# A change to a kernel

A Trainium2 kernel in raw Bass. Each change is traced through the code before it is run; then its result is given, and at the end why.

## The inputs

From the reference program:

~~~python
kernel_name = 'mk_metaformer_d4_conv_nchw128_r4_93643e'
~~~

The reference program's inputs, by name, type and shape:

~~~text
x: float32 [8, 32, 16, 16]
L0_conv_Wq: float32 [32, 32]
L0_conv_bq: float32 [32]
L0_conv_Wk: float32 [32, 32]
L0_conv_bk: float32 [32]
L0_conv_Wv: float32 [32, 32]
L0_conv_bv: float32 [32]
L0_ffn_router_w: float32 [32, 8]
L0_ffn_router_b: float32 [8]
L0_ffn_expert_w: float32 [8, 32, 32]
L0_ffn_expert_b: float32 [8, 32]
L1_conv_W: float32 [32, 32, 3, 3]
L1_ffn_gate_w: float32 [16, 32]
L1_ffn_gate_b: float32 [16]
L1_ffn_weight1: float32 [16, 33, 128]
L1_ffn_weight2: float32 [16, 129, 32]
L2_conv_Wv: float32 [32, 32]
L2_conv_bv: float32 [32]
L2_conv_Wom: float32 [32, 108]
L2_conv_bom: float32 [108]
L2_conv_Wo: float32 [32, 32]
L2_conv_gamma: float32 [32]
L2_conv_beta: float32 [32]
L2_conv_Wc: float32 [32, 32]
L2_ffn_router_w: float32 [32, 8]
L2_ffn_router_b: float32 [8]
L2_ffn_expert_w: float32 [8, 32, 32]
L2_ffn_expert_b: float32 [8, 32]
L3_conv_Wk: float32 [32, 32]
L3_conv_bk: float32 [32]
L3_conv_Wq: float32 [32, 32]
L3_conv_bq: float32 [32]
L3_conv_Wv: float32 [32, 32]
L3_conv_bv: float32 [32]
L3_conv_Wu: float32 [32, 32]
L3_conv_bu: float32 [32]
L3_conv_pos_enc: float32 [4, 3969]
L3_ffn_gate_w: float32 [16, 32]
L3_ffn_gate_b: float32 [16]
L3_ffn_weight1: float32 [16, 33, 128]
L3_ffn_weight2: float32 [16, 129, 32]
~~~

## The kernel

This version passes the check below. Parts that the changes do not touch are left out, as marked.

~~~python
import concourse.bass as bass
from concourse import mybir
from contextlib import ExitStack
B, C, HH, WW = 8, 32, 16, 16
NPIX = HH * WW
P = 128
B4 = P // C
NBH = B // B4
NT = B * NPIX // P
F = NT * C
E8 = 8
E16, HID = 16, 128
HEADS, HC = 4, 8
G, CG, K9 = 4, 8, 9
NA, NR = 2, 9
GP = G // 2
PADW = HH + 2
KG = K9 * G
COLS = 2 * CG * NR
HYN = KG * NR
TRIO = 3 * GP * COLS
PRN = 3 * TRIO
IMQ = 6
VALS = 2 * B4 * CG
VALUE_ROWS = (0, 5, NR)
VALUE_PIECES = len(VALUE_ROWS)
PIECES = ((0, 0), (0, 1), (0, 2), (1, 0), (1, 1))
LAST_PIECES = ((0, 0), (0, 1), (1, 0), (1, 1), (0, 2), (1, 2))
ROWS_AFTER = {(0, 1): (0, 1), (1, 1): (1, 2), (1, 2): (2, 3), (2, 0): (3, 4), (2, 1): (4, 5), (2, 2): (5, 6), (3, 0): (6, 7),
# ... lines 30 to 35 stand in the diff
NEAR = 12 * WW
TURNED_BY_ACT = 2
NORM_BANKS = ((0, 7), (0, 3), (0, 1), (0, 5), (5, 3), (0, 5), (0, 1), (0, 5))
FAR = 2.0 ** 100
FILL_BN = (6, 6)
FILL_LAST = 1
FILL_TAIL, FILL_HATS = 12, 2
# ... lines 43 to 56 left out
def distance_jobs():
    act, one, two = [], [], []
# ... lines 59 to 78 left out
    at, out = 0, {}
    for name, n in spec:
        out[name] = at
        at += n
    return out, at
HEAD = 128 + 4
# ... lines 85 to 91 stand in the diff
WB_SPEC = [("r0", 32), ("rb0", E8), ("ew0", 256), ("eb0", 512),
           ("lw", 72), ("wf", 288), ("w3", 3 * C),
           ("gw0", 256), ("gb0", P), ("w10", E16 * HID), ("w20", E16 * C), ("b20", E16)]
WB, NWB = columns(WB_SPEC)
WC_SPEC = [("om", B4 * 3 * KG), ("bom", 3 * KG), ("val", G * VALS), ("bval", VALS), ("wo", 128), ("wo4", 128),
           ("gamma", 1), ("beta", 1), ("wc", 128),
           ("r1", 32), ("rb1", E8), ("ew1", 256), ("eb1", 512)]
WC, NWC = columns(WC_SPEC)
# ... lines 100 to 102 left out
WD, NWD = columns(WD_SPEC)
def metaformer(nc, x_in, cst_in, wa_in, wb_in, wc_in, wd_in, out):
    fp32 = mybir.dt.float32
    ALU, ACT, AX = mybir.AluOpType, mybir.ActivationFunctionType, mybir.AxisListType
    with ExitStack() as ctx:
# ... lines 108 to 112 left out
        def view(t, col, dims, p0=0, n=P):
            if isinstance(t, tuple):
                t, first = t
                col = first + col
            if isinstance(t, Bank):
                t, col = psum, t.at + col
            w = t.shape[1]
            return bass.AP(t, p0 * w + col, [[w, n]] + [list(d) for d in dims])
        sem = lambda name: ctx.enter_context(nc.semaphore(name))
# ... lines 122 to 124 left out
        cst, wa, wb, wc, wd = sb("cst", NCST), sb("wa", NWA), sb("wb", max(NWB, 2 * PRN)), sb("wc", NWC), sb("wd", NWD)
# ... lines 126 to 128 left out
        mx, nm, rs, den, e0 = (sb(n, 64) for n in ("mx", "nm", "rs", "den", "e0"))
# ... lines 130 to 133 left out
        RINGS = sb("RINGS", 18 * F)
        PTS, SM, YG = (RINGS, 0), (RINGS, TURNED * 512), (RINGS, 2 * TURNED * 512)
        PR, EXB = (RINGS, 0), (RINGS, 8 * 512)
# ... lines 137 to 142 left out
        HB, HT, PA = (QC, 0), (QC, F), (QC, 2 * F)
        OC = sb("OC", P, C)
        OB = sb("OB", B * C)
        c1, c2 = sb("c1", 4), sb("c2", 4)
        base = sb("base", 2 * 3 * KG)
        OM = sb("OM", 3 * B * 2 * KG)
        LX, LY, MM = ((OM, t * B * 2 * KG) for t in range(3))
# ... lines 150 to 156 stand in the diff
        def prd(i, half):
            return (wb if i % 2 else PRD, half * PRN)
        KC, YV = (PRD, 0), (PRD, F)
        K0 = (YC, 0)
        XR, XS = (PRD, 0), (PRD, XRN)
        DVE_RING = ((RINGS, 0), (RINGS, SLOT), (wd, 0))
        ACT_RING = ((RINGS, 2 * SLOT), (RINGS, 3 * SLOT), (wd, SLOT))
        psum = ctx.enter_context(nc.psum_tensor("bank", [P, 8 * 512], fp32))
        class Bank:
            def __init__(self, i):
                self.at = 512 * i
            def __getitem__(self, key):
                rows, cols = key
                first = cols.start or 0
                return psum[rows, self.at + first:self.at + (512 if cols.stop is None else cols.stop)]
        bank = [Bank(i) for i in range(8)]
# ... lines 173 to 178 left out
        NORM_SRC = (twice(bank[4]), None, moe_out, halves_out, twice(bank[7]), halves_out, moe_out, twice(bank[2]))
        def cv(name, n, c=0, p0=0, np_=P):
            return cst[p0:p0 + np_, CST[name] + c:CST[name] + c + n]
        ident = cv("ident", 128)
        head_s = sem("head_loaded")
        x_in_s, cst_s, wa_s, wb_s, wc_s, wd_s, out_s = (
            sem(n) for n in ("x_loaded", "cst_loaded", "wa_loaded", "wb_loaded", "wc_loaded", "wd_loaded", "stored"))
        dve_chain, pool_set, km_clear = sem("dve_chain"), sem("pool_set"), sem("km_clear")
        x_turned, xt_kept, bu_added = sem("x_turned"), sem("xt_kept"), sem("bu_added")
        centred, sq_made = sem("centred"), sem("sq_made")
        var_ready, sd_ready, xn_ready, xn_turned, xnc_ready = (
            sem(n) for n in ("var_ready", "sd_ready", "xn_ready", "xn_turned", "xnc_ready"))
        q_done, k_done, v_done, qc_ready, k0_ready, vt_ready, bqh_ready = (
            sem(n) for n in ("q_done", "k_done", "v_done", "qc_ready", "k0_ready", "vt_ready", "bqh_ready"))
        scored, nm_ready, p_ready, pt_done, pts_ready, pts_by_act, av_done = (
            sem(n) for n in ("scored", "nm_ready", "p_ready", "pt_done", "pts_ready", "pts_by_act", "av_done"))
        vz_clear, vz_ready = sem("vz_clear"), sem("vz_ready")
        yg_ready, yg_turned = sem("yg_ready"), sem("yg_turned")
        kc_ready, vm_ready, scored3, nm3_ready, p3_ready, pt3_done, pts3_dve, pts3_act = (
            sem(n) for n in ("kc_ready", "vm_ready", "scored3", "nm3_ready", "p3_ready", "pt3_done", "pts3_dve", "pts3_act"))
        av3_done, yv_ready, yv_turned = (sem(n) for n in ("av3_done", "yv_ready", "yv_turned"))
        pad_asked, pad_ready = sem("pad_asked"), sem("pad_ready")
        att_ready, att_turned, attc_ready, u_done = (
            sem(n) for n in ("att_ready", "att_turned", "attc_ready", "u_done"))
        routed, gate_ready, ex_ready, expert_done, expert_kept, weighed = (
            sem(n) for n in ("routed", "gate_ready", "ex_ready", "expert_done", "expert_kept", "weighed"))
        second_ready, ratio_ready, shares_ready = sem("second_ready"), sem("ratio_ready"), sem("shares_ready")
        halved, last_halved, mixed_done = sem("halved"), sem("last_halved"), sem("mixed_done")
        pa_set, h_turned, ht_ready = sem("pa_set"), sem("h_turned"), sem("ht_ready")
        gw_ready, gw_turned, gwt_ready = (sem(n) for n in ("gw_ready", "gw_turned", "gwt_ready"))
        xr_act, xr_dve, xs_loaded, linear_done, squared, l2_done, d2_ready, l2_ready, lo_ready, lo_turned = (
            sem(n) for n in ("xr_act", "xr_dve", "xs_loaded", "linear_done", "squared", "l2_done", "d2_ready", "l2_ready",
                             "lo_ready", "lo_turned"))
        d_ready, d_used, a_ready, a_used = (
            sem(n) for n in ("d_ready", "d_used", "a_ready", "a_used"))
        ec_logits, ec_twice, ec_max, ec_exp, g_ready, g_turned, gt_ready, pooled, pa_ready = (
            sem(n) for n in ("ec_logits", "ec_twice", "ec_max", "ec_exp", "g_ready", "g_turned", "gt_ready", "pooled", "pa_ready"))
# ... lines 216 to 227 stand in the diff
            sem(n) for n in ("smp_ready", "smp_turned", "sc_ready", "mean_done", "mean_ready", "sum_ready", "sum_done", "cen_ready",
                             "sq_ready", "sq_done", "bn_ready", "dc_ready"))
        bsd_ready, yc_ready, wc_done = (sem(n) for n in ("bsd_ready", "yc_ready", "wc_done"))
        fin_turned, fin_dve, fin_act = sem("fin_turned"), sem("fin_dve"), sem("fin_act")
        block = ctx.enter_context(nc.Block())
# ... lines 233 to 244 left out
        def after(eng, s, value):
            if not isinstance(value, int) or value > 0:
                eng.wait_ge(s, value)
        @block.sync
        def _(sp):
# ... lines 250 to 252 left out
            sp.dma_start(cst[:, HEAD:], cst_in[:, HEAD:]).then_inc(cst_s, 16)
            sp.dma_start(wa[:, :], wa_in).then_inc(wa_s, 16)
            sp.dma_start(wb[:, 0:NWB], wb_in).then_inc(wb_s, 16)
            sp.dma_start(wc[:, :], wc_in).then_inc(wc_s, 16)
# ... lines 257 to 261 left out
            sp.wait_ge(lo_ready, NBH)
# ... lines 263 to 269 left out
        def _(pool):
            def ones_row(turn):
                pool.memset(view(PA, 0, [[1, F]], n=C), 0.0).then_inc(pa_set, 1)
                pool.wait_ge(pa_set, 2 * turn + 1)
                pool.memset(view(PA, 0, [[1, F]], C, 1), 1.0).then_inc(pa_set, 1)
            pool.memset(VZ[:, :], 0.0).then_inc(vz_clear, 1)
            pool.memset(view(XR, 0, [[1, XRN]]), 0.0).then_inc(pool_set, 1)
            ones_row(0)
            pool.wait_ge(pa_set, 2)
            pool.memset(LXA[:, :], 0.0).then_inc(lxa_clear, 1)
# ... lines 280 to 286 stand in the diff
                                             view(cst, CST["yg"], [[0, 3], [0, 3 * G], [1, NR]]), ALU.subtract)
# ... lines 288 to 297 stand in the diff
                first, second = (view(prd(i, half), t * TRIO, [[1, TRIO]]) for t in range(2))
                pool.tensor_tensor(second, second, first, ALU.add).then_inc(paired, 1)
            def last(turn, b, half):
                i = B * turn + b
                pool.wait_ge(prod_used, IMQ * i + 5 + half)
# ... lines 303 to 305 left out
                pool.tensor_tensor(second, second, third, ALU.add).then_inc(paired, 1)
            def top2(turn):
                by_e = view(S1, 0, [[E8, NT], [1, E8]])
                pool.wait_ge(ratio_ready, turn + 1)
                pool.tensor_tensor(sd[:, :], EX[:, 0:NT], mean[:, :], ALU.mult).then_inc(shares_ready, 1)
                pool.tensor_tensor(by_e, by_e, view(mean, 0, [[1, NT], [0, E8]]), ALU.mult).then_inc(shares_ready, 1)
                for s in range(ON_POOL):
                    pool.wait_ge(weighed, turn * 8 + s + 1)
                    first, last = (view(PR, s * 512 + o, [[256, 2], [1, 128]]) for o in (0, 128))
                    pool.tensor_tensor(first, first, last, ALU.add).then_inc(halved, 1)
# ... lines 316 to 325 stand in the diff
                    pairs(turn, b, 0)
                    if b + 1 < B:
                        masked(turn, b + 1)
                    pairs(turn, b, 1)
                    last(turn, b, 0)
                    last(turn, b, 1)
            pool.wait_ge(prod_done, 2 * B * 6)
            pool.memset(view(VM, 0, [[1, HEADS * F]]), 0.0).then_inc(km_clear, 1)
# ... lines 334 to 337 left out
        def _(act):
# ... lines 339 to 342 left out
            def deviations(n, eps):
# ... lines 344 to 348 left out
                for bh in range(NBH):
                    act.wait_ge(var_ready, NBH * n + bh + 1)
                    act.activation(sd[:, 8 * bh:8 * bh + 8], var[:, 8 * bh:8 * bh + 8], ACT.Sqrt, scale=1.0 / C,
                                   bias=cv(eps, 1)).then_inc(sd_ready, 1)
                if NORM_SRC[n] is not None:
                    for bh in range(NBH):
                        bk, at = NORM_SRC[n][bh]
                        ins = act.activation(XT[:, bh * NPIX:(bh + 1) * NPIX], bk[:, at:at + NPIX], ACT.Copy)
                    ins.then_inc(xt_kept, 1)
            def norm(n, eps, then=None):
                deviations(n, eps)
                for bh in range(NBH):
                    act.wait_ge(xn_turned, turned(n, bh))
                    act.activation(XNC[:, bh * NPIX:(bh + 1) * NPIX], bank[NORM_BANKS[n][bh]][:, 0:NPIX],
                                   ACT.Copy).then_inc(xnc_ready, 1)
                if then is not None:
                    table(then)
            def queries0(bh):
                act.wait_ge(q_done, bh + 1)
                act.activation(QC[:, bh * NPIX:(bh + 1) * NPIX], (bank[1], bank[6])[bh][:, 0:NPIX], ACT.Identity,
                               bias=wa[:, WA["bq0"]:WA["bq0"] + 1]).then_inc(qc_ready, 1)
            def attend():
                for s in range(B):
# ... lines 372 to 384 left out
                    for j in range(2):
                        u, at = 2 * s + j, s * 512 + j * NEAR
                        ins = act.activation(view(SM, at, [[1, NEAR]]), view(SM, at, [[1, NEAR]]), ACT.Exp, scale=-1.0,
                                             bias=nm[:, u:u + 1], accum_out=rs[:, u:u + 1])
# ... lines 389 to 408 left out
            def expert_choice(turn):
# ... lines 410 to 420 left out
                act.activation(view(HB, 0, [[1, F]]), bank[4][:, :], ACT.Gelu).then_inc(h_ready, 1)
                act.wait_ge(h_turned, turn + 1)
                act.activation(view(HT, 0, [[1, F]]), bank[0][:, :], ACT.Copy).then_inc(ht_ready, 1)
            act.dma_start(cst[:, 0:HEAD], cst_in[:, 0:HEAD]).then_inc(head_s, 16)
# ... lines 425 to 439 left out
            for bh in range(NBH):
                act.wait_ge(xn_turned, NBH * 2 + 2 * bh + 1)
                spread_out(lambda o, i: act.activation(o, i, ACT.Copy), bh, 0).then_inc(xr_act, 1)
# ... lines 443 to 455 left out
            act.activation(D2[:, :], D2[:, :], ACT.Sqrt).then_inc(l2_ready, 1)
            norm(3, "eps5", then=ACT.Exp)
            expert_choice(0)
            norm(4, "eps6")
# ... lines 460 to 467 stand in the diff
                    ins = act.activation(view(HY, B4 * 2 * HYN + r, [[HYN, 2 * B4], [NR, 3], [3 * NR, 3 * G]]),
                                         view(LY, B4 * 2 * KG, [[KG, 2 * B4], [3 * G, 3], [1, 3 * G]]), ACT.Abs, scale=-1.0,
                                         bias=cv("yg", 1, r))
                ins.then_inc(hy_apart, 1)
            def rows_hat(i):
                turn, b = divmod(i, B)
                hy = view(HY, b * 2 * HYN, [[1, 2 * HYN]])
                if b < B4:
                    act.wait_ge(dy_ready, B4 * turn + b + 1)
                    act.activation(hy, hy, ACT.Abs).then_inc(hy_abs, 1)
                    act.wait_ge(hy_abs, B4 * turn + b + 1)
                else:
                    act.wait_ge(hy_apart, len(ROWS_AFTER) * (turn + 1))
                act.activation(hy, hy, ACT.Relu, scale=-1.0, bias=cv("one", 1)).then_inc(hy_ready, 1)
            def hats(i, t):
                if i > 1:
# ... lines 484 to 513 stand in the diff
                            points_out(i + 1)
                        if (b, t) in ROWS_AFTER:
                            rows_apart(turn, ROWS_AFTER[b, t])
                    if b == 0:
                        rows_hat(i + 1)
                for bh in range(NBH):
                    act.wait_ge(smp_turned, NBH * turn + bh + 1)
                    act.activation(YC[:, bh * NPIX:(bh + 1) * NPIX], bank[7 - bh][:, 0:NPIX], ACT.Copy).then_inc(sc_ready, 1)
# ... lines 522 to 528 left out
                act.activation(c2[:, 1:2], bank[2][:, 0:1], ACT.Sqrt, bias=cv("eps5", 1)).then_inc(bsd_ready, 1)
                act.wait_ge(bn_ready, turn + 1)
                if turn == 0:
                    for bh in range(NBH):
                        act.activation(YC[:, bh * NPIX:(bh + 1) * NPIX], ACC[:, bh * NPIX:(bh + 1) * NPIX], ACT.Relu,
                                       scale=c1[:, 2:3], bias=wc[:, WC["beta"]:WC["beta"] + 1]).then_inc(dc_ready, 1)
            act.wait_ge(wc_s, 16)
# ... lines 536 to 542 left out
            def heads(h):
                act.activation(QC[:, h * F:(h + 1) * F], bank[7][:, :], ACT.Identity, scale=cv("hm", 1, h),
                               bias=bqh[:, h:h + 1]).then_inc(qc_ready, 1)
            def probabilities(s):
                act.wait_ge(nm3_ready, s + 1)
                for j in range(2):
                    u, at = 2 * s + j, s % 6 * 512 + j * 256
                    ins = act.activation(view(SM3, at, [[1, 256]]), view(SM3, at, [[1, 256]]), ACT.Exp, scale=-1.0,
                                         bias=nm[:, u:u + 1], accum_out=rs[:, u:u + 1])
# ... lines 552 to 579 left out
        def _(dve):
            links = [0]
            def link(ins):
                links[0] += 1
                ins.then_inc(dve_chain, 1)
                dve.wait_ge(dve_chain, links[0])
# ... lines 586 to 589 left out
            def norm(n, sums=None, first=0, step=1):
# ... lines 591 to 594 left out
                one = lambda t, bh: t[:, bh * half:(bh + 1) * half]
# ... lines 596 to 640 left out
            def top2(turn):
                by_e = lambda t: view(t, 0, [[E8, NT], [1, E8]])
                one = lambda t: view(t, 0, [[1, NT], [0, E8]])
                keys = view(cst, CST["keys"], [[0, NT], [1, E8]])
# ... lines 645 to 676 left out
                for s in range(ON_POOL, NT // 2):
                    dve.wait_ge(weighed, turn * 8 + s + 1)
                    first, last = (view(PR, s * 512 + o, [[256, 2], [1, 128]]) for o in (0, 128))
# ... lines 680 to 756 left out
            for bh in range(NBH):
                acc, l1, l2 = (view(t, bh * at, [[step, HH], [1, WW]]) for t, at, step in
                               ((ACC, NPIX, WW), (bank[2], WW, 2 * WW), (D2, WW, 2 * WW)))
                link(dve.scalar_tensor_tensor(acc, l1, wsd[:, 0:1], l2, ALU.subtract, ALU.subtract))
                dve.scalar_tensor_tensor(acc, acc, -1.0, l2, ALU.mult, ALU.subtract).then_inc(lo_ready, 1)
            norm(3, lo_turned, 1)
            expert_choice(0, wb, {"b2": WB["b20"]})
            dve.wait_ge(wc_s, 16)
            dve.tensor_tensor(view(base, 0, [[3 * KG, 2], [1, 3 * KG]]), view(cst, CST["geo"], [[3 * KG, 2], [1, 3 * KG]]),
# ... lines 766 to 816 stand in the diff
                after(dve, smp_ready, i - 1)
                dve.wait_ge(prod_done, q + 1)
                dve.tensor_tensor(view(prd(i, half), t * TRIO, [[3 * COLS, GP], [6 * NR, CG], [1, 6 * NR]]),
                                  view(bank[q % 2 * 2], 0, [[512, GP], [6 * NR, CG], [1, 6 * NR]]),
                                  view(HY, (i % B * 2 + half) * HYN + t * 3 * G * NR, [[6 * NR, GP], [0, CG], [1, 6 * NR]]),
                                  ALU.mult).then_inc(prod_used, 1)
            def sums(i, half, part):
# ... lines 824 to 841 left out
                dve.wait_ge(prod_used, IMQ * i + 5 + half)
                dve.wait_ge(paired, 4 * i + 1 + half)
                dve.tensor_reduce(view(SMT, at + c, [[1, C // 4]]),
                                  view(prd(i, half), TRIO + c * 3 * NR, [[3 * NR, C // 4], [TRIO, 2], [1, 3 * NR]]), AX.XY,
                                  ALU.add)
# ... lines 847 to 858 stand in the diff
                        sample(i, *divmod(u, 2))
                        if b and u < len(PIECES):
                            sums(i - 1, *PIECES[u])
                        elif b == B - 1:
                            sums(i, *LAST_PIECES[0])
                        if b in (2, 3) and u == 2:
                            value_piece(turn, b - 2)
                for piece in LAST_PIECES[1:]:
# ... lines 867 to 870 left out
                dve.tensor_scalar(c1[:, 0:1], bank[3][:, 0:1], -1.0, None, ALU.mult).then_inc(mean_ready, 1)
                dve.wait_ge(mean_ready, turn + 1)
                for bh in range(NBH):
                    dve.wait_ge(sq_ready, NBH * turn + bh + 1)
                    dve.tensor_scalar(ACC[:, bh * NPIX:(bh + 1) * NPIX], bank[4 - 4 * bh][:, 0:NPIX], c1[:, 0:1],
                                      wc[:, WC["gamma"]:WC["gamma"] + 1], ALU.add, ALU.mult).then_inc(cen_ready, 1)
# ... lines 877 to 882 left out
            for bh in range(NBH):
                half = lambda t: t[:, bh * NPIX:(bh + 1) * NPIX]
                link(dve.tensor_scalar(half(ACC), half(ACC), c1[:, 2:3], wc[:, WC["beta"]:WC["beta"] + 1], ALU.mult, ALU.add))
                dve.tensor_tensor(half(YC), half(ACC), half(XNC), ALU.add).then_inc(yc_ready, 1)
# ... lines 887 to 893 left out
            dve.tensor_scalar(view(KC, 0, [[1, F]]), bank[6][:, :], wd[:, WD["bk1"]:WD["bk1"] + 1], None, ALU.add).then_inc(kc_ready, 1)
# ... lines 895 to 897 left out
            dve.tensor_tensor(view(VM, 0, [[F + HC, HEADS], [C, NT], [1, HC]]), by_head(bank[5], 0, C),
                              by_head(wd, WD["bv1"], 0), ALU.add).then_inc(vm_ready, 1)
            dve.wait_ge(xt_kept, 6)
# ... lines 901 to 938 left out
        def _(pe):
# ... lines 940 to 943 left out
            def keep_warm(bk, count):
                for _ in range(count):
                    pe.matmul(bk[:, 0:P], ident, ident, start=True, stop=True)
# ... lines 947 to 957 left out
            def w_(t, at, n=P, p0=0, np_=P):
                return t[p0:p0 + np_, at:at + n]
# ... lines 960 to 968 left out
            def attend():
# ... lines 970 to 995 left out
                def values(bh):
                    pe.wait_ge(pts_ready, 3 + 4 * bh)
                    pe.wait_ge(pts_by_act, 1)
                    pe.wait_ge(vz_ready, 2)
                    for j in range(2):
                        for own in (True, False):
                            for b4 in range(B4):
                                ins = pe.matmul(values_bank[bh][C * b4:C * b4 + C, j * P:(j + 1) * P],
                                                view(VT if own else VZ, ((2 * bh + j) * B4 + b4) * C, [[1, C]]),
                                                view(PTS, (B4 * bh + b4) * 512 + (2 * j if own else 1) * P, [[1, P]]),
                                                start=own, stop=not own, skip_group_check=True)
                    ins.then_inc(av_done, 1)
# ... lines 1008 to 1030 left out
            def top2(turn, w, at, nx):
                ones = view(cst, CST["one"], [[0, P]], n=1)
                pe.matmul(bank[1][:, 0:P], ones, view(w, at["rb"], [[0, NT], [1, E8]], n=1), start=True, stop=False,
                          skip_group_check=True)
# ... lines 1035 to 1059 left out
                for bh in range(NBH):
                    pe.matmul(moe_out[bh][0][:, 0:NPIX], GT[:, 0:P], w_(w, at["eb"] + bh * NPIX, NPIX), start=False, stop=False,
                              skip_group_check=True)
# ... lines 1063 to 1079 left out
            def expert_choice(turn, w, at, nx):
# ... lines 1081 to 1111 left out
                for e in range(E16):
                    q, j = divmod(e, 4)
                    ins = pe.matmul(bank[4][C * j:C * (j + 1), q * HID:(q + 1) * HID], view(PA, e * C, [[1, C]], n=C + 1),
                                    w[0:C + 1, at["w1"] + e * HID:at["w1"] + (e + 1) * HID], start=True, stop=True,
                                    skip_group_check=True)
# ... lines 1117 to 1133 left out
                if turn:
                    for bh in range(NBH):
                        pe.matmul(bank[(7, 6)[bh]][:, 0:NPIX], OB[:, bh * P:(bh + 1) * P], GX[:, :], start=False, stop=True,
                                  skip_group_check=True).then_inc(fin_turned, 1)
# ... lines 1138 to 1158 left out
            for bh in range(NBH):
                pe.wait_ge(xn_ready, NBH * 2 + bh + 1)
                for pair in range(2):
                    for j in range(2):
                        for half in range(2):
                            t = 8 * bh + 4 * half + 2 * pair + j
                            for copy in range(4):
                                ins = pe.matmul(view(bank[(0, 1, 3, 4)[2 * bh + pair]], j * NPIX + half * P, [[1, P]],
                                                     C * copy, C), XN[:, t * C:(t + 1) * C], ident, start=True, stop=True,
                                                skip_group_check=True)
# ... lines 1169 to 1201 left out
            pe.wait_ge(xt_kept, 2)
            for bh in range(NBH):
                residual(halves_out[bh][0], 0, bh * NPIX, NPIX)
            for bh in range(NBH):
                pe.wait_ge(lo_ready, bh + 1)
                for half in range(2):
                    g = 2 * bh + half
                    ins = pe.matmul(halves_out[bh][0][:, half * P:(half + 1) * P], ACC[:, g * P:(g + 1) * P], ident,
                                    start=False, stop=True, skip_group_check=True)
                ins.then_inc(lo_turned, 1)
            gate_bias(wb, WB["gb0"])
            norm(3)
            expert_choice(0, wb, {"gw": WB["gw0"], "w1": WB["w10"], "w2": WB["w20"]}, 3)
            def based():
                pe.wait_ge(base_ready, 1)
                pe.matmul(bank[4][:, 0:6 * KG], ident, base[:, :], start=True, stop=False, skip_group_check=True)
# ... lines 1218 to 1223 stand in the diff
            def turn_points(turn, b):
                i = B * turn + b
                pe.wait_ge(lxa_ready, pointed(turn, b))
# ... lines 1227 to 1239 stand in the diff
            def products(turn, n):
                b, (t, half) = n // IMQ, divmod(n % IMQ, 2)
                i, q = B * turn + b, IMQ * B * turn + n
# ... lines 1243 to 1250 stand in the diff
                for k3 in range(3):
                    for gp in range(GP):
                        ins = pe.matmul(view(bank[q % 2 * 2 + gp], k3 * NR, [[3 * NR, 2 * CG], [1, NR]]),
                                        view(HX, b % 2 * HXN + (3 * t + k3) * NPIX + half * P, [[1, P]], 64 * gp, 64),
                                        view(VB, b * COLS, [[NR, 2 * CG], [1, NR]], 64 * gp, 64),
                                        start=True, stop=True, skip_group_check=True)
                ins.then_inc(prod_done, 1)
            def deform(turn, src):
# ... lines 1259 to 1265 stand in the diff
                    for r in range(first, end):
                        at = VALS * (r - first if bh else r)
                        for g in range(G):
                            ins = pe.matmul(view(bk, at, [[1, VALS]], 32 * g, 32),
                                            view(XW, (bh * NR + r) * NA * WW, [[1, NA * WW]]),
                                            w_(wc, WC["val"] + VALS * g, VALS), start=True, stop=True, skip_group_check=True)
                    return ins
                for half in range(2):
# ... lines 1274 to 1289 stand in the diff
                values_at = {2 * IMQ + 1: 0, 3 * IMQ + 1: 1}
                points_at = {0: 1}
                points_at.update({IMQ * b - 8: b for b in range(2, B)})
                for n in range(IMQ * B):
                    products(turn, n)
                    if n >= IMQ * (B - 1):
                        keep_warm(bank[7], FILL_LAST)
# ... lines 1297 to 1300 left out
                    if n in values_at:
                        piece = values_at[n]
                        pe.wait_ge(lxt_ready, B * turn + piece + 4)
                        values(1, bank[7], *VALUE_ROWS[piece:piece + 2]).then_inc(val_done, 1)
# ... lines 1305 to 1325 left out
                pe.matmul(bank[3][:, 0:1], w_(wc, WC["wo4"]), c1[:, 1:2], start=True, stop=True).then_inc(mean_done, 1)
                mixed(1)
                keep_warm(bank[5], FILL_BN[0])
                for bh in range(NBH):
                    pe.wait_ge(sq_ready, NBH * turn + bh + 1)
                    ins = pe.matmul(bank[2][:, 0:1], cv("avg", P), c2[:, 3 * bh:3 * bh + 1], start=(bh == 0), stop=bool(bh),
                                    skip_group_check=True)
# ... lines 1333 to 1438 left out
def _constants(np):
    c = np.zeros((P, NCST), np.float32)
    def put(name, a):
        c[:, CST[name]:CST[name] + a.shape[1]] = a
# ... lines 1443 to 1446 left out
    for half in range(2):
# ... lines 1448 to 1451 left out
        c[:, CST["floor"] + half] = np.where(npad > 0, 0.0, -NEG)
        c[:, CST["npad"] + half] = npad
        geo = np.zeros((P, 3, K9, G))
        k = np.arange(K9)
        geo[:, 0] = (qx[:, None] + k % 3 - 1)[:, :, None]
        geo[:, 1] = (qy[:, None] + k // 3 - 1)[:, :, None]
        c[:, CST["geo"] + half * 3 * KG:CST["geo"] + (half + 1) * 3 * KG] = geo.reshape(P, -1)
    put("one", np.ones((P, 1)))
# ... lines 1460 to 1466 stand in the diff
    put("yg", np.tile(np.arange(NR), (P, 1)))
    rep = p[:, None] // C == np.arange(60) - 28
    put("rep1", rep)
    put("rep2", 2.0 * rep)
    put("nhalf", np.full((P, C), -0.5))
    on_dve = np.zeros((8, 9))
    for g, taps in DVE_JOBS:
        on_dve[g, list(taps)] = 1
    ky, kx, f = np.arange(3)[None, :, None], np.minimum(p // C, 2)[:, None, None], np.arange(C)[None, None]
# ... lines 1476 to 1478 left out
    put("keys", np.tile(E8 - np.arange(E8), (P, 1)))
    put("dtaps", on_dve[p % C // 4])
    return c
def _layouts(np, a):
# ... lines 1483 to 1488 left out
    def rows(v):
        return np.tile(v.reshape(1, -1), (P, 1))
# ... lines 1491 to 1526 left out
    val, bval = np.zeros((B4, C, G, B4, CG, 2), f), np.zeros((G, 32, B4, CG, 2), f)
# ... lines 1528 to 1533 left out
    wc = pack(WC, NWC, {"om": blocks(a["L2_conv_Wom"][:, kinds]), "bom": rows(a["L2_conv_bom"][kinds]),
# ... lines 1535 to 1541 left out
    for half in range(2):
        q = half * P + p
        at = (pix[None] // WW - q[:, None] // WW + HH - 1) * span + pix[None] % WW - q[:, None] % WW + WW - 1
# ... lines 1545 to 1565 left out
~~~

## The check

Each version is built for the chip and then run in the instruction-level simulator with its race detector on. The run must end, and the outputs must be finite and agree with the reference within bounds. A version can fail by a data race, a semaphore race, a deadlock, NaN or inf, wrong values, a read of memory that it has not written, or a refusal by the build. The simulator fills memory that was never written with NaN and refuses most reads of bytes that still belong to an earlier tile.

## Change 1, to the kernel above

~~~diff
--- before.py
+++ after.py
@@ -30,6 +30,7 @@
               (3, 1): (7, 8), (3, 2): (8, 9)}
 HXN = K9 * NPIX
 LXW = 96
+XPW = WW + 2
 BIG = 1e30
 NEG = -3e38
 TURNED = 8
@@ -85,7 +86,7 @@
 CST_SPEC = [("ident", 128), ("one", 1), ("eps6", 1), ("eps5", 1), ("zero", 1),
             ("mask", 512), ("floor", 2), ("npad", 2), ("hm", HEADS), ("geo", 2 * 3 * KG), ("select", 3 * P), ("mx", 1), ("part", 1), ("yg", NR),
             ("rep1", 60), ("rep2", 60), ("nhalf", C), ("dsel", 3 * C), ("avg", 128),
-            ("ecmask", B), ("keys", E8), ("dtaps", 9)]
+            ("ecmask", B), ("keys", E8), ("dtaps", 9), ("last", 1), ("past", 1), ("edge", 1)]
 CST, NCST = columns(CST_SPEC)
 WA_SPEC = [("q0", 128), ("k0", 128), ("v0", 128), ("bq0", 1), ("bk0", 1), ("bv0", 32)]
 WA, NWA = columns(WA_SPEC)
@@ -150,7 +151,8 @@
         AM = sb("AM", B * 2 * KG)
         LXA = sb("LXA", B * 2 * LXW)
         VB = sb("VB", B * COLS)
-        HX, LXT, XW = (RINGS, 0), (RINGS, 2 * HXN), (RINGS, 2 * HXN + 2 * NPIX)
+        HX, LXT, XW, XD = (RINGS, 0), (RINGS, 2 * HXN), (RINGS, 2 * HXN + 2 * NPIX), (RINGS, 2 * HXN + 2 * NPIX + 2 * NR * NA * WW)
+        XP, BV = (RINGS, 16 * F), (RINGS, 16 * F + NBH * HH * XPW)
         HY = sb("HY", B * 2 * HYN)
         PRD = sb("PRD", 2 * PRN)
         SMT = sb("SMT", F)
@@ -216,12 +218,16 @@
         h_done, h_ready, o_done, oc_ready, oc_turned, ob_ready, ec_out = (
             sem(n) for n in ("h_done", "h_ready", "o_done", "oc_ready", "oc_turned", "ob_ready", "ec_out"))
         base_ready, mm_ready = sem("base_ready"), sem("mm_ready")
-        om_done, om_used, val_done, val_used, lxa_ready, xw_ready, lxa_clear = (
-            sem(n) for n in ("om_done", "om_used", "val_done", "val_used", "lxa_ready", "xw_ready", "lxa_clear"))
+        om_done, edge_ready, val_done, val_used, lxa_ready, xw_ready, lxa_clear = (
+            sem(n) for n in ("om_done", "edge_ready", "val_done", "val_used", "lxa_ready", "xw_ready", "lxa_clear"))
+        xp_clear, xp_ready, xd_ready, bv_ready = (sem(n) for n in ("xp_clear", "xp_ready", "xd_ready", "bv_ready"))
+        POINTS = ((0, 1, bank[4], 3 * KG), (1, B4 - 1, bank[0], 512), (B4, B4, bank[3], 4 * 512))
+        def pieces_of(group):
+            return ((0, 1), (1, 1)) if group == 2 else ((0, 2),)
         def pointed(turn, b):
             return 3 * turn + (1 if b == 0 else 2 if b < B4 else 3)
-        t_done, lxt_ready, sel_done, abs_done, hat_ready, dy_ready, hy_abs, hy_apart, hy_ready, hym_ready, prod_done, prod_used = (
-            sem(n) for n in ("t_done", "lxt_ready", "sel_done", "abs_done", "hat_ready", "dy_ready", "hy_abs", "hy_apart", "hy_ready",
+        t_done, lxt_ready, sel_done, hat_ready, dy_ready, hy_abs, hy_apart, hy_ready, hym_ready, prod_done, prod_used = (
+            sem(n) for n in ("t_done", "lxt_ready", "sel_done", "hat_ready", "dy_ready", "hy_abs", "hy_apart", "hy_ready",
                              "hym_ready", "prod_done", "prod_used"))
         paired, wo_done = sem("paired"), sem("wo_done")
         smp_ready, smp_turned, sc_ready, mean_done, mean_ready, sum_ready, sum_done, cen_ready, sq_ready, sq_done, bn_ready, dc_ready = (
@@ -280,7 +286,7 @@
             by_trio = lambda t, col: view(t, col, [[NR, 3], [3 * NR, 3 * G], [1, NR]])
             by_point = lambda t, n: view(t, n * KG, [[3 * G, 3], [1, 3 * G], [0, NR]])
             def rows_off(turn, b):
-                pool.wait_ge(lxa_ready, pointed(turn, b if b < 2 else B4))
+                pool.wait_ge(lxa_ready, pointed(turn, b))
                 after(pool, prod_used, IMQ * B * turn)
                 for half in range(2):
                     ins = pool.tensor_tensor(by_trio(HY, (2 * b + half) * HYN), by_point(LY, 2 * b + half),
@@ -288,10 +294,22 @@
                 ins.then_inc(dy_ready, 1)
             def masked(turn, b):
                 pool.wait_ge(hy_ready, B * turn + b + 1)
+                pool.wait_ge(mm_ready, pointed(turn, b))
                 for half in range(2):
                     hy = by_trio(HY, (2 * b + half) * HYN)
                     ins = pool.tensor_tensor(hy, hy, by_point(MM, 2 * b + half), ALU.mult)
                 ins.then_inc(hym_ready, 1)
+            def second_differences(turn, bh):
+                n = NBH * turn + bh + 1
+                xp, xd = bh * HH * XPW, bh * HH * (XPW - 1)
+                pool.wait_ge(xp_ready, n)
+                shifted = lambda s: view(XP, xp + s, [[XPW, HH], [1, XPW - 1]])
+                pool.tensor_tensor(view(XD, xd, [[XPW - 1, HH], [1, XPW - 1]]), shifted(1), shifted(0), ALU.subtract).then_inc(xd_ready, 1)
+                pool.wait_ge(xd_ready, n)
+                after(pool, val_done, VALUE_PIECES * turn)
+                shifted = lambda s: view(XD, xd + s, [[XPW - 1, NR], [7 * (XPW - 1), NA], [1, WW]])
+                pool.tensor_tensor(view(XW, bh * NR * NA * WW, [[NA * WW, NR], [WW, NA], [1, WW]]), shifted(1), shifted(0),
+                                   ALU.subtract).then_inc(xw_ready, 1)
             def pairs(turn, b, half):
                 i = B * turn + b
                 pool.wait_ge(prod_used, IMQ * i + 3 + half)
@@ -316,10 +334,17 @@
             pool.wait_ge(pa_set, 2)
             top2(0)
             pool.wait_ge(cst_s, 16)
+            pool.wait_ge(wc_s, 16)
+            pool.wait_ge(lo_ready, NBH)
+            pool.memset(view(XP, 0, [[1, NBH * HH * XPW]]), 0.0).then_inc(xp_clear, 1)
+            pool.tensor_tensor(view(BV, 0, [[1, VALS]]), view(wc, WC["bval"], [[1, VALS]]), view(cst, CST["edge"], [[0, VALS]]),
+                               ALU.mult).then_inc(bv_ready, 1)
             for turn in range(2):
+                second_differences(turn, 0)
                 rows_off(turn, 0)
+                second_differences(turn, 1)
+                masked(turn, 0)
                 rows_off(turn, 1)
-                masked(turn, 0)
                 rows_off(turn, 2)
                 rows_off(turn, 3)
                 for b in range(B):
@@ -460,8 +485,16 @@
             def points_out(i):
                 act.wait_ge(t_done, i + 1)
                 after(act, sel_done, 9 * (i - 1))
-                act.activation(view(LXT, i % 2 * NPIX, [[1, NPIX]], n=LXW), bank[7][0:LXW, 0:NPIX],
-                               ACT.Copy).then_inc(lxt_ready, 1)
+                act.activation(view(LXT, i % 2 * NPIX, [[1, NPIX]], n=LXW), bank[7 if i % B else 6][0:LXW, 0:NPIX], ACT.Relu,
+                               scale=-1.0, bias=cst[0:LXW, CST["last"]:CST["last"] + 1]).then_inc(lxt_ready, 1)
+            def right_edge(turn, group):
+                b, count, bk, half_step = POINTS[group]
+                act.wait_ge(lxa_ready, 3 * turn + group + 1)
+                for half, halves in pieces_of(group):
+                    ins = act.activation(view(LX, (2 * b + half) * KG, [[KG, halves], [2 * KG, count], [1, KG]]),
+                                         view(bk, half * half_step, [[half_step, halves], [3 * KG, count], [1, KG]]), ACT.Relu, scale=-1.0,
+                                         bias=cv("past", 1))
+                ins.then_inc(edge_ready, 1)
             def rows_apart(turn, rows):
                 act.wait_ge(lxa_ready, pointed(turn, B4))
                 for r in range(*rows):
@@ -484,30 +517,26 @@
                     act.wait_ge(prod_done, IMQ * (i - 2) + 2 * t + 2)
                 hx = i % 2 * HXN + 3 * t * NPIX
                 act.wait_ge(sel_done, 9 * i + 3 * t + 3)
-                act.activation(view(HX, hx, [[NPIX, 3], [1, NPIX]]), view(bank[4], 0, [[512, 3], [1, NPIX]]), ACT.Abs,
-                               bias=cv("mx", 1)).then_inc(abs_done, 1)
-                act.wait_ge(abs_done, 3 * i + t + 1)
-                act.activation(view(HX, hx, [[1, 3 * NPIX]]), view(HX, hx, [[1, 3 * NPIX]]), ACT.Relu, scale=-1.0,
-                               bias=cv("one", 1)).then_inc(hat_ready, 1)
+                act.activation(view(HX, hx, [[NPIX, 3], [1, NPIX]]), view(bank[4], 0, [[512, 3], [1, NPIX]]), ACT.Relu, scale=-1.0,
+                               bias=cv("mx", 1)).then_inc(hat_ready, 1)
             def deform(turn, src, src_ready, counts):
-                after(act, val_done, VALUE_PIECES * turn)
+                act.wait_ge(xp_clear, 1)
+                after(act, xd_ready, NBH * turn)
                 for bh in range(NBH):
                     act.wait_ge(src_ready, counts[bh])
-                    act.activation(view(XW, bh * NR * NA * WW, [[NA * WW, NR], [WW, NA], [1, WW]]),
-                                   view(src, bh * NPIX, [[WW, NR], [7 * WW, NA], [1, WW]]), ACT.Copy).then_inc(xw_ready, 1)
-                act.wait_ge(lxa_ready, pointed(turn, 0))
-                act.activation(view(MM, 0, [[KG, 2], [1, KG]]), view(bank[4], 2 * KG, [[3 * KG, 2], [1, KG]]),
-                               ACT.Copy).then_inc(mm_ready, 1)
+                    act.activation(view(XP, bh * HH * XPW + 2, [[XPW, HH], [1, WW]]), view(src, bh * NPIX, [[WW, HH], [1, WW]]),
+                                   ACT.Copy).then_inc(xp_ready, 1)
+                right_edge(turn, 0)
                 for b in range(B):
                     i = B * turn + b
                     if b == 0:
                         points_out(i)
-                        act.wait_ge(lxa_ready, pointed(turn, 1))
-                        act.activation(view(MM, 2 * KG, [[KG, 2], [2 * KG, B4 - 1], [1, KG]]),
-                                       view(bank[0], 2 * KG, [[512, 2], [3 * KG, B4 - 1], [1, KG]]), ACT.Copy).then_inc(mm_ready, 1)
+                        right_edge(turn, 1)
                         rows_hat(i)
                     for t in range(3):
                         hats(i, t)
+                        if b == 0 and t == 0:
+                            right_edge(turn, 2)
                         if t == 0 and b > 1:
                             rows_hat(i)
                         if t == 1 and b + 1 < B:
@@ -766,51 +795,51 @@
                               view(wc, WC["bom"], [[0, 2], [1, 3 * KG]]), ALU.add).then_inc(base_ready, 1)
             dve.wait_ge(base_ready, 1)
             norm(4, ec_out, 1, 0)
-            def first_points(turn, bk, half_step, b, count):
-                dve.wait_ge(om_done, 6 * turn + (2 if b == 0 else 4))
-                am = view(AM, 2 * b * KG, [[KG, 2], [2 * KG, count], [1, KG]])
-                ly = view(bk, KG, [[half_step, 2], [3 * KG, count], [1, KG]])
+            def points(turn, group):
+                b, count, bk, half_step = POINTS[group]
+                dve.wait_ge(om_done, 2 * (3 * turn + group + 1))
+                if group == 2:
+                    dve.wait_ge(val_done, VALUE_PIECES * turn + 1)
+                def beyond(test):
+                    for half, halves in pieces_of(group):
+                        ins = dve.tensor_scalar(view(AM, (2 * b + half) * KG, [[KG, halves], [2 * KG, count], [1, KG]]),
+                                                view(bk, half * half_step + KG, [[half_step, halves], [3 * KG, count], [1, KG]]),
+                                                8.0, -FAR, test, ALU.mult)
+                    link(ins)
                 def columns_of(a):
                     for half in range(2):
                         ins = dve.tensor_tensor(view(LXA, (2 * b + half) * LXW + a, [[2 * LXW, count], [32, 3], [NA, 12]]),
                                                 view(AM, (2 * b + half) * KG, [[2 * KG, count], [12, 3], [1, 12]]),
                                                 view(bk, half * half_step, [[3 * KG, count], [12, 3], [1, 12]]), ALU.add)
                     return ins
-                link(dve.tensor_scalar(am, ly, 8.0, FAR, ALU.is_ge, ALU.mult))
+                beyond(ALU.is_ge)
                 columns_of(0)
                 for half in range(2):
                     ins = dve.scalar_tensor_tensor(view(LY, (2 * b + half) * KG, [[2 * KG, count], [1, KG]]),
-                                                   view(AM, (2 * b + half) * KG, [[2 * KG, count], [1, KG]]), -7.0 / FAR,
+                                                   view(AM, (2 * b + half) * KG, [[2 * KG, count], [1, KG]]), 7.0 / FAR,
                                                    view(bk, half * half_step + KG, [[3 * KG, count], [1, KG]]), ALU.mult, ALU.add)
                 link(ins)
-                link(dve.tensor_scalar(am, ly, 8.0, FAR, ALU.is_lt, ALU.mult))
+                beyond(ALU.is_lt)
                 columns_of(1).then_inc(lxa_ready, 1)
-            def offsets(turn, half):
-                dve.wait_ge(om_done, 6 * turn + 5 + half)
-                dve.tensor_tensor(view(OM, (2 * B4 + half) * KG, [[2 * B * KG, 3], [2 * KG, B4], [1, KG]]),
-                                  view(bank[half], 0, [[KG, 3], [3 * KG, B4], [1, KG]]),
-                                  view(base, half * 3 * KG, [[KG, 3], [0, B4], [1, KG]]), ALU.add).then_inc(om_used, 1)
-                dve.wait_ge(om_used, 2 * turn + half + 1)
-            def points(b, count):
-                at, n = b * 2 * KG, count * 2 * KG
-                flat = lambda t: view(t, at, [[1, n]])
-                twelves = lambda t: view(t, at, [[12, n // 12], [1, 12]])
-                lxa = [view(LXA, b * 2 * LXW + a, [[32, n // 12], [NA, 12]]) for a in range(NA)]
-                link(dve.tensor_scalar(flat(AM), flat(LY), 8.0, None, ALU.is_ge))
-                dve.scalar_tensor_tensor(lxa[0], twelves(AM), BIG, twelves(LX), ALU.mult, ALU.add)
-                link(dve.scalar_tensor_tensor(flat(LY), flat(AM), -7.0, flat(LY), ALU.mult, ALU.add))
-                link(dve.tensor_scalar(flat(AM), flat(AM), -1.0, 1.0, ALU.mult, ALU.add))
-                dve.scalar_tensor_tensor(lxa[1], twelves(AM), BIG, twelves(LX), ALU.mult, ALU.add).then_inc(lxa_ready, 1)
+            def modulation(turn, group):
+                b, count, bk, half_step = POINTS[group]
+                dve.wait_ge(edge_ready, 3 * turn + group + 1)
+                for half in range(2):
+                    at = (2 * b + half) * KG
+                    ins = dve.scalar_tensor_tensor(view(MM, at, [[2 * KG, count], [1, KG]]), view(LX, at, [[2 * KG, count], [1, KG]]), 1.0,
+                                                   view(bk, half * half_step + 2 * KG, [[3 * KG, count], [1, KG]]), ALU.min, ALU.mult)
+                ins.then_inc(mm_ready, 1)
             def values(turn):
+                dve.wait_ge(bv_ready, 1)
                 dve.wait_ge(val_done, VALUE_PIECES * turn + 1)
                 dve.tensor_tensor(view(VB, 0, [[NR, VALS], [1, NR]]), view(bank[2], 0, [[1, VALS], [VALS, NR]]),
-                                  view(wc, WC["bval"], [[1, VALS], [0, NR]]), ALU.add).then_inc(val_used, 1)
+                                  view(BV, 0, [[1, VALS], [0, NR]]), ALU.add).then_inc(val_used, 1)
             def value_piece(turn, piece):
                 first, end = VALUE_ROWS[piece:piece + 2]
                 dve.wait_ge(val_done, VALUE_PIECES * turn + piece + 2)
                 dve.tensor_tensor(view(VB, B4 * COLS + first, [[NR, VALS], [1, end - first]]),
                                   view(bank[7], 0, [[1, VALS], [VALS, end - first]]),
-                                  view(wc, WC["bval"], [[1, VALS], [0, end - first]]), ALU.add).then_inc(val_used, 1)
+                                  view(BV, 0, [[1, VALS], [0, end - first]]), ALU.add).then_inc(val_used, 1)
             def sample(i, t, half):
                 q = IMQ * i + 2 * t + half
                 dve.wait_ge(hym_ready, i + 1)
@@ -847,12 +876,13 @@
             def deform(turn):
                 if turn == 0:
                     dve.wait_ge(lxa_clear, 1)
-                first_points(turn, bank[4], 3 * KG, 0, 1)
-                first_points(turn, bank[0], 512, 1, B4 - 1)
+                points(turn, 0)
+                points(turn, 1)
+                modulation(turn, 0)
+                modulation(turn, 1)
+                points(turn, 2)
                 values(turn)
-                offsets(turn, 0)
-                offsets(turn, 1)
-                points(B4, B4)
+                modulation(turn, 2)
                 for b in range(B):
                     i = B * turn + b
                     for u in range(IMQ):
@@ -1218,6 +1248,10 @@
                 for half in range(2):
                     pe.matmul(bank[half][:, 0:9 * KG], ident, view(base, half * 3 * KG, [[0, 3], [1, 3 * KG]]), start=True, stop=False,
                               skip_group_check=True)
+            def based_last():
+                for half in range(2):
+                    pe.matmul(bank[3 + 4 * half][:, 0:12 * KG], ident, view(base, half * 3 * KG, [[0, 4], [1, 3 * KG]]), start=True, stop=False,
+                              skip_group_check=True)
             based()
             norm(4)
             pe.wait_ge(wc_s, 16)
@@ -1227,13 +1261,17 @@
                 after(pe, lxt_ready, i)
                 if b in (4, 5):
                     pe.wait_ge(val_used, VALUE_PIECES * turn + b - 2)
+                if b == 1:
+                    pe.wait_ge(mm_ready, 3 * turn + 3)
                 for half in range(2):
-                    ins = pe.transpose(bank[7][0:LXW, half * P:(half + 1) * P], view(LXA, (b * 2 + half) * LXW, [[1, LXW]]), ident)
+                    ins = pe.transpose(bank[7 if b else 6][0:LXW, half * P:(half + 1) * P], view(LXA, (b * 2 + half) * LXW, [[1, LXW]]), ident)
                 ins.then_inc(t_done, 1)
             def spread(turn, k):
                 i, t = B * turn + k // 3, k % 3
                 pe.wait_ge(lxt_ready, i + 1)
-                after(pe, abs_done, 3 * i + t)
+                after(pe, hat_ready, 3 * i + t)
+                if k == 0:
+                    pe.wait_ge(mm_ready, 3 * turn + 1)
                 for quad in range(3):
                     pe.matmul(bank[4 + quad][:, 0:NPIX], cv("select", P, t * P, 32 * quad, 32),
                               view(LXT, i % 2 * NPIX, [[1, NPIX]], 32 * quad, 32), start=True, stop=True).then_inc(sel_done, 1)
@@ -1243,8 +1281,10 @@
                 if half == 0:
                     pe.wait_ge(hat_ready, 3 * i + t + 1)
                 if n == 0:
-                    pe.wait_ge(om_used, 2 * turn + 2)
+                    pe.wait_ge(mm_ready, 3 * turn + 2)
                     pe.wait_ge(val_used, VALUE_PIECES * turn + 1)
+                if n == 1:
+                    pe.wait_ge(mm_ready, 3 * turn + 3)
                 if n == IMQ * B4:
                     pe.wait_ge(val_used, VALUE_PIECES * (turn + 1))
                 after(pe, prod_used, q - 1)
@@ -1259,7 +1299,7 @@
                 def offsets(bk, at, b, count, half):
                     g = 2 * (b // B4) + half
                     pe.matmul(bk[:, at:at + count * 3 * KG], src[:, g * P:(g + 1) * P],
-                              w_(wc, WC["om"] + b % B4 * 3 * KG, count * 3 * KG), start=(b == B4), stop=True,
+                              w_(wc, WC["om"] + b % B4 * 3 * KG, count * 3 * KG), start=False, stop=True,
                               skip_group_check=True).then_inc(om_done, 1)
                 def values(bh, bk, first, end):
                     pe.wait_ge(xw_ready, NBH * turn + bh + 1)
@@ -1274,16 +1314,16 @@
                     offsets(bank[4], half * 3 * KG, 0, 1, half)
                 for half in range(2):
                     offsets(bank[half], 0, 1, B4 - 1, half)
-                values(0, bank[2], 0, 4)
+                pe.wait_ge(*((dc_ready, 2) if turn else (xnc_ready, 8)))
+                pe.wait_ge(xt_kept, 4)
+                based_last()
+                for half in range(2):
+                    offsets(bank[3 + 4 * half], 0, B4, B4, half)
                 turn_points(turn, 0)
-                values(0, bank[2], 4, NR).then_inc(val_done, 1)
+                values(0, bank[2], 0, NR).then_inc(val_done, 1)
                 spread(turn, 0)
-                pe.wait_ge(lxa_ready, pointed(turn, 1))
-                pe.wait_ge(mm_ready, 2 * turn + 2)
-                pe.wait_ge(*((dc_ready, 2) if turn else (xnc_ready, 8)))
-                for half in range(2):
-                    offsets(bank[half], 0, B4, B4, half)
-                keep_warm(bank[7], FILL_HATS)
+                pe.wait_ge(mm_ready, 3 * turn + 2)
+                keep_warm(bank[0], FILL_HATS)
                 spread(turn, 1)
                 spread_at = {1: 2, 3: 3, 5: 4, 6: 5}
                 spread_at.update({2 * k - 5: k for k in range(6, 3 * B)})
@@ -1460,7 +1500,10 @@
     put("eps6", np.full((P, 1), 1e-6))
     put("eps5", np.full((P, 1), 1e-5))
     put("hm", (p[:, None] % C // HC == np.arange(HEADS)) * np.float32(HC ** -0.5))
-    put("mx", -(p[:, None] % WW))
+    put("mx", WW - p[:, None] % WW)
+    put("last", np.full((P, 1), WW - 1))
+    put("past", np.full((P, 1), WW))
+    put("edge", (p[:, None] % WW == 0) * 1.0 - (p[:, None] % WW == 1))
     put("part", np.full((P, 1), 1.0 / (B * NPIX)))
     row, col = p[:, None] % 32, np.arange(3 * P)[None]
     put("select", (row // 8 == col // P) & (row % 8 == col % P // WW) & (p[:, None] < LXW))
~~~

### Trace

1. The diff, in order.
- Constants: XPW=18; CST gains last, past, edge.
- RINGS gains XD, XP, BV views.
- Semaphores: om_used and abs_done go; edge_ready, xp_clear, xp_ready, xd_ready, bv_ready come. POINTS puts group 0 in bank 4, group 1 in banks 0 and 1, group 2 in banks 3 and 7.
- Pool: rows_off waits for pointed(turn, b), masked waits for mm_ready, second_differences builds XW, XP is cleared, BV is made.
- ACT: points_out becomes Relu(15-x), with bank 6 for b=0; right_edge writes LX; hats becomes one Relu; deform fills XP.
- DVE: points(group) and modulation(group) replace first_points, offsets and the old points; the value adds use BV.
- PE: based_last; b=0 transposes into bank 6; group 2 offsets accumulate in banks 3 and 7; value rows 0..8 go in one call; keep_warm moves to bank 0; waits move to mm_ready.
- Host: mx, last, past, edge.

2. RINGS space. F=512, so RINGS has 9216 columns. HX is 0..4607, LXT 4608..5119, XW 5120..5695 (2·9·2·16=576), XD 5696..6239 (2·16·17=544), XP 8192..8767 (2·16·18), BV 8768..8831. They are disjoint and fit.

3. Is the new interpolation the same function? LXT = relu(15-x) clamps x at 15. The hat is relu(16-m-LXT) = relu(x'-(m-1)) for m=0..15. Hat(x-c) is relu(x-c+1)-2relu(x-c)+relu(x-c-1), so the weight for m is v[m]-2v[m-1]+v[m-2]. XP holds two zeros and then v; XD[j]=XP[j+1]-XP[j]; XW[m]=XD[m+1]-XD[m], which gives that weight. The last read is XD[16] of 17. A constant bias becomes +1 at m=0 and -1 at m=1, which is "edge". For x>15, min(relu(16-x),1) multiplies the modulation. The unused half now gets -FAR, so LXT is about FAR and the hat is 0; LY gets -FAR·7/FAR=-7. The algebra closes.

4. XP and XD writers. The memset follows `pool.wait_ge(lo_ready, NBH)` and incs xp_clear; ACT waits for xp_clear before filling columns 2..17. Pool waits for xp_ready n, then for xd_ready n before the second subtract. In turn 1 ACT waits for xd_ready 2 before rewriting XP, and the XW write waits for val_done 3. Ordered. BV is written before bv_ready, on which DVE waits. Pool operands are all SBUF, which is legal.

5. Counts. Per turn lxa_ready, edge_ready and mm_ready each rise 3, in group order 0, 1, 2, each from one engine. om_done rises 6, and points waits for 2, 4, 6. hat_ready replaces abs_done at 3i+t, and the single Relu is now the only reader of what spread writes to banks 4..6. All of these match.

6. Could the order deadlock? DVE runs points 0, points 1, modulation 0, modulation 1, points 2, values, modulation 2. ACT runs edge 0, points_out 0, edge 1, rows_hat, hats t=0, edge 2. PE runs offsets, turn_points 0 (needs lxa 1), values (needs xw_ready from Pool), spread 0 (needs mm 1), then mm 2. Modulation 1 needs edge 2, which needs t_done 1, which of this turn's counts needs only lxa 1. Pool's masked(0) needs hy_ready 1, from rows_hat(0), whose dy_ready 1 comes from the preceding rows_off(0). Products n=0 needs mm 2 and n=1 needs mm 3, both of which come from DVE without any product. No cycle.

7. PSUM sharing across engines. Bank 4: DVE points 0, then ACT edge 0 (lxa 1), then DVE modulation 0 (edge 1), then PE spread 0 (mm 1). Banks 0 and 1: the same chain, and keep_warm(bank[0]) waits for mm 2. Bank 6: the transposes are read by points_out before spread 0, which waits for lxt_ready. Bank 7 for b=1 waits for mm 3. Before based_last, `xnc_ready, 8` covers the norm(4) read of bank 3 and `xt_kept, 4` covers the copy out of bank 7. The ACT and DVE reads of group 2 are chained as well.

8. Contents of bank 3. based_last writes `bank[3 + 4 * half][:, 0:12 * KG]`, columns 0..431, with start=True; then `offsets(bank[3 + 4 * half], 0, B4, B4, half)` accumulates there. After that PE runs turn_points and `values(0, bank[2], 0, NR)`. Does that call stay in bank 2? VALS = 2·4·8 = 64 and, with bh=0, `at = VALS * r`. For r=0 at=0; for r=4 at=256; for r=7 at=448, ending at 511; for r=8 at=512. `view` adds t.at=1024, so row 8 starts at psum column 1536, which is bank 3 column 0, and covers columns 0..63. The four g matmuls fill partitions 0..127 with start=True. The PSUM page of the Trainium skill says such a write overwrites the data it addresses.

9. Does DVE take the group 2 points before that write? `if group == 2: dve.wait_ge(val_done, VALUE_PIECES * turn + 1)` holds points(2) until the whole value call has completed. So the loss happens on every schedule, and it is no race: the wait orders it. The overwritten columns are x (0..35) and the first 28 y columns (36..63) of image 4, half 0. `columns_of`, the LY op and right_edge(turn, 2) then read projected feature values as coordinates. The old code kept these offsets in banks 0 and 1 and emptied them into OM, so bank 3 was free for row 8. DVE `values` still reads row 8 correctly through [VALS, NR] from bank 2.

10. Do the wrong numbers stay finite? The coordinates are small finite feature values. The hats clamp them, so image 4's first half is sampled at wrong columns for all nine taps and at wrong rows for seven. Batch statistics carry this into the other images, and turn 1 repeats the fault.

11. Forecast. Semaphores, space and algebra close. The certain fault is value row 8 landing on bank 3 columns 0..63, over the live group 2 offsets, before their first read. It gives finite, wrong outputs, with no race or hang ahead of it on the printed lines.

Verdict before the run: it gives wrong values (chance of passing: 5 in 100).

### Result

The version failed with a data race.

~~~text
PsumBankConflict: PSUM bank conflict (core 0): Activation READ(bank) and the earlier DVE READ(bank) both use PSUM bank 3, partitions 0-31, and nothing orders them: the earlier instruction is DVE instruction #217 and engine Activation is only synchronized with DVE instructions through #216.
Prior Instruction I-1536 : DVE TensorTensor wait:S[val_done]>=1 out=[dt.float32@VB_set:[[1152, 128], [1, 576]]] in=[dt.float32@bank_set+1024:[[4096, 128], [1, 64], [64, 9]], dt.float32@RINGS_set+8768:[[9216, 128], [1, 64], [0, 9]]] op=AluOpType.add  update:S[val_used]++1
Current Instruction I-628 : ACT Activation wait:S[lxa_ready]>=3 out=[dt.float32@OM_set+288:[[1728, 128], [72, 4], [1, 36]]] in=[dt.float32@bank_set+1536:[[4096, 128], [108, 4], [1, 36]], dt.float32@cst_set+1665:[[1667, 128], [1, 1]], -1, 0] func=ActivationFunctionType.Relu 
~~~

## Trying a fix

The message pairs DVE's add in `values` with ACT's `right_edge(turn, 2)` on bank 3. The add starts at `bank_set+1024` and steps [64, 9], so row 8 is read from 1536..1599. ACT reads [108, 4] and [1, 36] from 1536 after `lxa_ready` 3. That increment belongs to DVE #216, and `values` follows as #217. The change's `points(turn, 2)` before `values(turn)` sets it off, and step 7 wrongly called these reads chained. Steps 8 and 9 found the other half: row 8 also overwrites live offsets. The repair below changes both orders and places. Calling `values` first puts its read behind `lxa_ready`. Starting group 2 at column VALS = 64 frees row 8's columns; 64 + 432 = 496 still fits a bank. Moving columns alone would leave the same-bank conflict.

~~~diff
--- before.py
+++ after.py
@@ -222,5 +222,5 @@
             sem(n) for n in ("om_done", "edge_ready", "val_done", "val_used", "lxa_ready", "xw_ready", "lxa_clear"))
         xp_clear, xp_ready, xd_ready, bv_ready = (sem(n) for n in ("xp_clear", "xp_ready", "xd_ready", "bv_ready"))
-        POINTS = ((0, 1, bank[4], 3 * KG), (1, B4 - 1, bank[0], 512), (B4, B4, bank[3], 4 * 512))
+        POINTS = ((0, 1, bank[4], 3 * KG), (1, B4 - 1, bank[0], 512), (B4, B4, (bank[3], VALS), 4 * 512))
         def pieces_of(group):
             return ((0, 1), (1, 1)) if group == 2 else ((0, 2),)
@@ -881,6 +881,6 @@
                 modulation(turn, 0)
                 modulation(turn, 1)
+                values(turn)
                 points(turn, 2)
-                values(turn)
                 modulation(turn, 2)
                 for b in range(B):
@@ -1251,5 +1251,5 @@
             def based_last():
                 for half in range(2):
-                    pe.matmul(bank[3 + 4 * half][:, 0:12 * KG], ident, view(base, half * 3 * KG, [[0, 4], [1, 3 * KG]]), start=True, stop=False,
+                    pe.matmul(bank[3 + 4 * half][:, VALS:VALS + 12 * KG], ident, view(base, half * 3 * KG, [[0, 4], [1, 3 * KG]]), start=True, stop=False,
                               skip_group_check=True)
             based()
@@ -1319,5 +1319,5 @@
                 based_last()
                 for half in range(2):
-                    offsets(bank[3 + 4 * half], 0, B4, B4, half)
+                    offsets(bank[3 + 4 * half], VALS, B4, B4, half)
                 turn_points(turn, 0)
                 values(0, bank[2], 0, NR).then_inc(val_done, 1)
~~~

`lxa_ready` 3 now follows the add in `values`, so ACT's bank 3 read is ordered, and row 8 at 0..63 misses the offsets at 64..495. Row 8's start=True clears written bits only after group 2's accumulation is issued, so its data stays. `view` accepts a tuple holding a Bank. No count changes, and `values` waits only for PE and Pool work that `points(turn, 2)` needed or that precedes it. Hidden faults may remain in later bank uses or in turn 1. Chance of passing: 82 in 100.

The patched version passed the check.

The pass confirms that the new order and the moved columns together clear the check; neither hunk ran alone, and the patched version was not run on a chip. It cures the fault and keeps the change. It gives up the overlap of the value add with ACT's group 2 edge read, which was the conflict, and the group 2 points now come after the value add. The `val_done` wait inside `points(turn, 2)` is now redundant and harmless. Two sentences before the patch need correcting. The read in `values` now comes before the third `lxa_ready` increment, not behind it; it is ACT's read that waits behind that increment. And step 7 did not call the two conflicting reads chained: it spoke of the reads of group 2, which are chained, and left out the read in `values`.

## Why change 1 failed

The deciding rule, in the message and in the Trainium skill's PSUM page, is that two engines may not use one bank and quadrant at once, two reads included. The page measured ScalarE-read with VectorE-read raising the error on trn2, mostly with wrong reader data, so a chip could return both. Before the change, DVE's value read also reached bank 3, but ACT's printed modulation reads used banks 4, 0 and 1.

The trace in hindsight. Step 7 checked only `points` and `modulation` against `right_edge`, and assumed that no other DVE read touched bank 3. Step 8 had already computed that row 8 lies there. Step 9 wrote that DVE `values` reads it "correctly", without placing that read between `points(turn, 2)` and `modulation(turn, 2)`.

Step 9's "it is no race" holds for the PE write against DVE `points`, yet it was taken as clearing bank 3. Step 11's forecast of wrong values with no race ahead of them therefore missed what the check reported.

The overwrite in steps 8 and 9 is sound arithmetic and a second real fault of this version. Its wrong values were not observed, because the conflict ended the check first. The patched version does not have it. Step 9's phrase that DVE reads row 8 "from bank 2" names only the base; the bytes are in bank 3.

To carry over. When a change gives a PSUM bank a new access from a second engine, list every access to that bank by address, including patterns that run over from the bank before. Check that each access by another engine to the same bank and quadrant is ordered before or after the new one, reads against reads included. A wait for one instruction of that engine does not order the instructions that follow it there.
